# A change to a kernel

A Trainium2 kernel in Tile. Each change is traced through the code before it is run; then its result is given, and at the end why.

## The inputs

From the reference program:

~~~python
kernel_name = 'mk_xattn_ffn_d1_seqx_r8_0ba293'
~~~

The reference program's inputs, by name, type and shape:

~~~text
x: float32 [32, 64, 512]
ctx_4096: float32 [32, 64, 512]
L0_xattn_Wq: float32 [64, 64]
L0_xattn_bq: float32 [64]
L0_xattn_Wk: float32 [64, 64]
L0_xattn_bk: float32 [64]
L0_xattn_Wv: float32 [64, 64]
L0_xattn_bv: float32 [64]
L0_xattn_Wo: float32 [64, 64]
L0_xattn_bo: float32 [64]
L0_ffn_gate_w: int32 [512, 1792]
L0_ffn_gate_z: int32 [4, 1792]
L0_ffn_gate_s: float32 [4, 1792]
L0_ffn_up_w: int32 [512, 1792]
L0_ffn_up_z: int32 [4, 1792]
L0_ffn_up_s: float32 [4, 1792]
L0_ffn_down_w: int32 [1792, 512]
L0_ffn_down_z: int32 [14, 512]
L0_ffn_down_s: float32 [14, 512]
~~~

## The kernel

This version passes the check below.

~~~python
from contextlib import ExitStack
import concourse.bass as bass
import concourse.tile as tile
from concourse import mybir
from concourse.bass import ts
from concourse.masks import make_identity
from concourse._compat import with_exitstack
F32 = mybir.dt.float32
F32R = mybir.dt.float32r
I32 = mybir.dt.int32
U32 = mybir.dt.uint32
AF = mybir.ActivationFunctionType
ALU = mybir.AluOpType
AX = mybir.AxisListType
EPS = 1e-5
N_MAX = 4095.0
S_MIN, S_MAX = 2.0**-40, 2.0**40
@with_exitstack
def kernel_body(
    ctx: ExitStack,
    tc: tile.TileContext,
    x: bass.AP,
    ctx_4096: bass.AP,
    Wq: bass.AP,
    bq: bass.AP,
    Wk: bass.AP,
    bk: bass.AP,
    Wv: bass.AP,
    bv: bass.AP,
    Wo: bass.AP,
    bo: bass.AP,
    gate_w: bass.AP,
    gate_z: bass.AP,
    gate_s: bass.AP,
    up_w: bass.AP,
    up_z: bass.AP,
    up_s: bass.AP,
    down_w: bass.AP,
    down_z: bass.AP,
    down_s: bass.AP,
    out: bass.AP,
):
    nc = tc.nc
    B, D, L = x.shape
    I = gate_w.shape[1]
    P = 128
    NH, HD = 8, L // 8
    KT = L // P
    FC = I // P
    LC = L // P
    NPAIR = B // 2
    PB = 4
    NBLK = NPAIR // PB
    TB = PB * P
    LANES = 2
    SCALE = 1.0 / HD**0.5
    x_rows = x.rearrange("(n b) d l -> (b d) n l", b=2)
    c_rows = ctx_4096.rearrange("(n b) d l -> (b d) n l", b=2)
    o_rows = out.rearrange("(n b) d l -> (b d) n l", b=2)
    dram = ctx.enter_context(tc.tile_pool(name="dram", bufs=1, space=bass.MemoryType.DRAM))
    x1_dram = dram.tile([P, NPAIR, L], F32, name="x1_dram")
    nd_dram = dram.tile([P, FC, L], F32, name="nd_dram")
    keep = ctx.enter_context(tc.tile_pool(name="keep", bufs=1))
    flag = keep.tile([1, 1], I32, tag="flag", name="flag")
    ident = keep.tile([P, P], F32, tag="ident", name="ident")
    nhalf = keep.tile([P, 1], F32, tag="nhalf", name="nhalf")
    small = ctx.enter_context(tc.tile_pool(name="small", bufs=LANES))
    def layernorm(dst: bass.AP, src: bass.AP, name: str):
        st = small.tile([P, nc.vector.BN_STATS_DIM], F32, tag="st", name=f"st_{name}")
        mv = small.tile([P, nc.vector.BN_AGGR_DIM], F32, tag="mv", name=f"mv_{name}")
        rs = small.tile([P, 1], F32, tag="rs", name=f"rs_{name}")
        nc.vector.bn_stats(st, src)
        nc.vector.bn_aggr(mv, st)
        nc.vector.tensor_scalar(rs, mv[:, 1:2], EPS, None, ALU.add)
        nc.gpsimd.tensor_tensor(rs, rs, nhalf, ALU.pow)
        nc.vector.tensor_scalar(dst, src, mv[:, 0:1], rs, ALU.subtract, ALU.mult)
    with ExitStack() as fast:
        const = fast.enter_context(tc.tile_pool(name="const", bufs=1))
        rows = fast.enter_context(tc.tile_pool(name="rows", bufs=2))
        att = fast.enter_context(tc.tile_pool(name="att", bufs=LANES))
        blk = fast.enter_context(tc.tile_pool(name="blk", bufs=2))
        stage = fast.enter_context(tc.tile_pool(name="stage", bufs=4))
        hid = fast.enter_context(tc.tile_pool(name="hid", bufs=3))
        ps_gu = fast.enter_context(tc.tile_pool(name="ps_gu", bufs=4, space=bass.MemoryType.PSUM))
        ps_d = fast.enter_context(tc.tile_pool(name="ps_d", bufs=2, space=bass.MemoryType.PSUM))
        ps_at = fast.enter_context(tc.tile_pool(name="ps_at", bufs=2, space=bass.MemoryType.PSUM))
        xr, hTh, hTl = {}, {}, {}
        def load_rows(p: int):
            xr[p] = rows.tile([P, L], F32, tag="x", name=f"x_{p}", bufs=4)
            nc.sync.dma_start(xr[p], x_rows[:, p, :])
        for p in range(LANES):
            load_rows(p)
        make_identity(nc, ident)
        nc.gpsimd.memset(nhalf, -0.5)
        w_nat = att.tile([P, 4, P], F32, tag="eT", name="w_nat")
        nc.vector.memset(w_nat, 0.0)
        for i, w in enumerate((Wq, Wk, Wv, Wo)):
            for b in range(2):
                nc.scalar.dma_start(w_nat[ts(b, D), i, ts(b, D)], w)
        bqk = const.tile([P, 2, D], F32, tag="bqk", name="bqk")
        for i, bias in enumerate((bq, bk)):
            nc.scalar.dma_start(bqk[:, i, :], bias.partition_broadcast(P))
        bvo = const.tile([P, 2], F32, tag="bvo", name="bvo")
        for i, bias in enumerate((bv, bo)):
            for b in range(2):
                nc.scalar.dma_start(bvo[ts(b, D), i : i + 1], bias.unsqueeze(1))
        zf = const.tile([2 * KT, I], F32R, tag="zf", name="zf")
        zdf = const.tile([FC, L], F32R, tag="zdf", name="zdf")
        CW = 512
        wide = [(c, min(CW, I - c)) for c in range(0, I, CW)]
        for at, n in wide:
            zi = stage.tile([P, CW], U32, tag="w", name=f"zi_{at}").bitcast(I32)
            nc.scalar.dma_start(zi[0:KT, :n], gate_z[:, at : at + n])
            nc.scalar.dma_start(zi[KT : 2 * KT, :n], up_z[:, at : at + n])
            nc.scalar.copy(zf[:, at : at + n], zi[0 : 2 * KT, :n])
        zdi = stage.tile([P, CW], U32, tag="w", name="zdi").bitcast(I32)
        nc.scalar.dma_start(zdi[:FC, :], down_z)
        nc.scalar.copy(zdf, zdi[:FC, :])
        NS = KT * FC
        s_nat = const.tile([NS, 3, P], F32, tag="s_nat", name="s_nat")
        for m, s in enumerate((gate_s, up_s, down_s)):
            nc.scalar.dma_start(s_nat[:, m, :], s.rearrange("g (c p) -> (g c) p", p=P))
        pw = ps_gu.tile([P, 4, P], F32, tag="gu", name="pw")
        for i in range(4):
            nc.tensor.transpose(pw[:, i, :], w_nat[:, i, :], ident)
        w_bd = const.tile([P, 4, P], F32, tag="w_bd", name="w_bd")
        nc.vector.tensor_copy(w_bd, pw)
        WQ, WK, WV, WO = (w_bd[:, i, :] for i in range(4))
        kbds, vbds = [], []
        for i in range(LANES):
            k = const.tile([P, KT, 2, P], F32, tag=f"kbd{i}", name=f"kbd{i}")
            v = const.tile([P, KT, 2, P], F32, tag=f"vbd{i}", name=f"vbd{i}")
            nc.gpsimd.memset(k, 0.0)
            nc.gpsimd.memset(v, 0.0)
            kbds.append(k)
            vbds.append(v)
        pS = ps_gu.tile([P, 3, NS], F32, tag="gu", name="pS")
        for m in range(3):
            nc.tensor.transpose(pS[:, m, :], s_nat[:, m, :], ident[:NS, :NS])
        s_all = const.tile([P, 3, NS], F32, tag="s_all", name="s_all")
        s_inv = const.tile([P, 3, NS], F32, tag="s_inv", name="s_inv")
        s_q = const.tile([P, 3, NS], F32, tag="s_q", name="s_q")
        nc.vector.tensor_copy(s_all, pS)
        nc.vector.reciprocal(s_inv, s_all)
        nc.vector.tensor_copy(s_q, s_all)
        n = NS - FC
        nc.vector.tensor_tensor(
            s_q[:, 0:2, 0:n], s_all[:, 0:2, 0:n], s_inv[:, 0:2, FC:], ALU.mult
        )
        def gu_scale(m: int, g: int, f: int) -> bass.AP:
            return s_q[:, m, g * FC + f : g * FC + f + 1]
        def d_scale(f: int, l: int) -> bass.AP:
            return s_all[:, 2, f * LC + l : f * LC + l + 1]
        ng = const.tile([P, KT, I], F32R, tag="ng", name="ng")
        nu = const.tile([P, KT, I], F32R, tag="nu", name="nu")
        ident_r = const.tile([16, 16], F32R, tag="ident_r", name="ident_r")
        nc.vector.tensor_copy(ident_r, ident[0:16, 0:16])
        n_steps = 2 * KT * len(wide) + FC
        n_top = const.tile([P, n_steps], F32, tag="n_top", name="n_top")
        def integers(dst: bass.AP, w: bass.AP, z: bass.AP, r: int, n: int, idx: int, name: str):
            w_sb = stage.tile([P, CW], U32, tag="w", name=f"w_{name}")
            nc.sync.dma_start(w_sb[:, :n].bitcast(I32), w)
            pz = ps_at.tile([P, CW], F32, tag="at", name=f"pz_{name}")
            k = z.shape[0]
            nc.tensor.matmul(
                pz[:, :n], ident_r[0:k, r : r + 1].to_broadcast([k, P]), z, start=True, stop=True
            )
            nc.vector.tensor_tensor_reduce(
                dst,
                w_sb[:, :n],
                pz[:, :n],
                scale=1.0,
                scalar=0.0,
                op0=ALU.subtract,
                op1=ALU.max,
                accum_out=n_top[:, idx : idx + 1],
            )
        def weight_steps():
            idx = 0
            for at, n in wide:
                for g in range(KT):
                    for m, (dst, w) in enumerate(((ng, gate_w), (nu, up_w))):
                        c = slice(at, at + n)
                        integers(
                            dst[:, g, c], w[ts(g, P), c], zf[:, c], m * KT + g, n, idx, f"{m}_{g}_{at}"
                        )
                        idx += 1
                        yield
                for f in range(at // P, (at + n) // P):
                    nd = stage.tile([P, L], F32R, tag="nd", name=f"nd_{f}", bufs=2)
                    integers(nd, down_w[ts(f, P), :], zdf, f, L, idx, f"d_{f}")
                    nc.sync.dma_start(nd_dram[:, f, :], nd.bitcast(F32))
                    idx += 1
                    yield
        def attention(p: int):
            t, i = divmod(p, PB)
            lane = p % LANES
            kbd, vbd = kbds[lane], vbds[lane]
            ps, tag = (ps_gu, "gu") if t == 0 else (ps_at, "at")
            def bank(shape: list[int], name: str):
                return ps.tile(shape, F32, tag=tag, name=f"{name}_{p}")
            c_sb = att.tile([P, L], F32, tag="c", name=f"c_{p}")
            nc.sync.dma_start(c_sb, c_rows[:, p, :])
            if p + LANES < NPAIR:
                load_rows(p + LANES)
            xn = att.tile([P, L], F32, tag="xn", name=f"xn_{p}")
            layernorm(xn, xr[p], f"a{p}")
            yield
            qT = att.tile([P, KT, 2, D], F32, tag="qT", name=f"qT_{p}")
            pk = bank([P, KT, 2, D], "pk")
            for c in range(KT):
                nc.tensor.matmul(pk[:, c, :, :], c_sb[:, ts(c, P)], WK, start=True, stop=True)
            for h in range(2):
                nc.vector.tensor_tensor(
                    kbd[ts(h, HD), :, :, ts(h, HD)].rearrange("p c b d -> p (c b) d"),
                    pk[ts(h, HD), :, :, :].rearrange("p c b d -> p (c b) d"),
                    bqk[ts(h, HD), 1, :].unsqueeze(1).to_broadcast([HD, 2 * KT, D]),
                    ALU.add,
                )
            yield
            pq = bank([P, KT, 2, D], "pq")
            for c in range(KT):
                nc.tensor.matmul(pq[:, c, :, :], xn[:, ts(c, P)], WQ, start=True, stop=True)
            nc.vector.tensor_tensor(
                qT.rearrange("p c b d -> p (c b) d"),
                pq.rearrange("p c b d -> p (c b) d"),
                bqk[:, 0, :].unsqueeze(1).to_broadcast([P, 2 * KT, D]),
                ALU.add,
            )
            yield
            pv = bank([P, 2, KT, HD], "pv")
            c_heads = c_sb.rearrange("p (c h k) -> p c h k", h=2, k=HD)
            for b in range(2):
                for h in range(2):
                    nc.tensor.matmul(
                        pv[ts(h, D), b, :, :],
                        WV[:, ts(b, D)],
                        c_heads[:, :, h, :],
                        start=True,
                        stop=True,
                    )
            for h in range(2):
                nc.scalar.activation(
                    vbd[ts(h, D), :, :, ts(h, HD)].rearrange("p c b k -> p b c k"),
                    pv[ts(h, D), :, :, :],
                    AF.Identity,
                    bias=bvo[ts(h, D), 0:1],
                )
            yield
            pss = bank([P, NH, D], "pss")
            for c in range(KT):
                for b in range(2):
                    nc.tensor.matmul(
                        pss[ts(b, D), 2 * c : 2 * c + 2, :].rearrange("p h e -> p (h e)"),
                        qT[:, c, b, :],
                        kbd[:, c, b, :],
                        start=True,
                        stop=True,
                    )
            mx = small.tile([P, NH], F32, tag="mx", name=f"mx_{p}")
            sm = small.tile([P, NH], F32, tag="sm", name=f"sm_{p}")
            e_sb = att.tile([P, NH, D], F32, tag="e", name=f"e_{p}")
            nc.vector.tensor_reduce(mx, pss, AX.X, ALU.max)
            nc.vector.tensor_tensor(
                e_sb, pss, mx.unsqueeze(2).to_broadcast([P, NH, D]), ALU.subtract
            )
            nc.scalar.activation(e_sb, e_sb, AF.Exp, scale=SCALE)
            yield
            nc.vector.tensor_reduce(sm, e_sb, AX.X, ALU.add)
            nc.vector.reciprocal(sm, sm)
            nc.gpsimd.tensor_tensor(
                e_sb, e_sb, sm.unsqueeze(2).to_broadcast([P, NH, D]), ALU.mult
            )
            yield
            pe = bank([P, KT, P], "pe")
            e_2d = e_sb.rearrange("p h e -> p (h e)")
            for c in range(KT):
                nc.tensor.matmul(pe[:, c, :], e_2d[:, ts(c, P)], WO, start=True, stop=True)
            eT = att.tile([P, KT, P], F32, tag="eT", name=f"eT_{p}")
            nc.scalar.copy(eT, pe)
            yield
            po = bank([P, L], "po")
            for c in range(KT):
                for b in range(2):
                    nc.tensor.matmul(
                        po[ts(b, D), ts(c, P)],
                        eT[:, c, ts(b, D)],
                        vbd[:, c, b, :],
                        start=True,
                        stop=True,
                    )
            nc.vector.scalar_tensor_tensor(xr[p], po, bvo[:, 1:2], xr[p], ALU.add, ALU.add)
            nc.sync.dma_start(x1_dram[:, p, :], xr[p])
            xn2 = att.tile([P, L], F32, tag="xn", name=f"xn2_{p}")
            layernorm(xn2, xr[p], f"f{p}")
            yield
            ph = bank([P, KT, P], "ph")
            for c in range(KT):
                nc.tensor.transpose(ph[:, c, :], xn2[:, ts(c, P)], ident)
            hi, lo = hTh[t][:, :, ts(i, P)], hTl[t][:, :, ts(i, P)]
            nc.scalar.copy(hi, ph)
            nc.vector.tensor_tensor(lo, ph, hi.bitcast(F32), ALU.subtract)
        def attention_steps(t: int):
            hTh[t] = blk.tile([P, KT, TB], F32R, tag="hTh", name=f"hTh_{t}")
            hTl[t] = blk.tile([P, KT, TB], F32R, tag="hTl", name=f"hTl_{t}")
            waiting = [attention(p) for p in range(t * PB, (t + 1) * PB)]
            active = []
            while active or waiting:
                if not active:
                    active = [waiting.pop(0) for _ in range(LANES)]
                for g in list(active):
                    if next(g, g) is g:
                        active.remove(g)
                yield
        h_hi, h_lo, y_sb, nd_sb = {}, {}, {}, {}
        def scale_bank(engine, bank: bass.AP, by: bass.AP):
            if engine is nc.scalar:
                nc.scalar.activation(bank, bank, AF.Copy, scale=by)
            else:
                nc.vector.tensor_scalar(bank, bank, by, None, ALU.mult)
        def gate_up(t: int, f: int):
            hi, lo = hTh[t], hTl[t]
            name = f"{t}_{f}"
            pg = ps_gu.tile([P, TB], F32, tag="gu", name=f"pg_{name}")
            pu = ps_gu.tile([P, TB], F32, tag="gu", name=f"pu_{name}")
            for g in range(KT):
                for m, acc, w in ((0, pg, ng), (1, pu, nu)):
                    for half in (hi, lo):
                        nc.tensor.matmul(
                            acc,
                            w[:, g, ts(f, P)],
                            half[:, g, :],
                            start=(g == 0 and half is hi),
                            stop=(g == KT - 1 and half is lo),
                            skip_group_check=True,
                        )
                    by = gu_scale(m, g, f)
                    if g < KT - 1:
                        scale_bank(nc.vector if m and g == 0 and f % 2 else nc.scalar, acc, by)
                    elif m == 0:
                        g_sb = hid.tile([P, TB], F32, tag="g", name=f"g_{name}", bufs=2)
                        nc.scalar.activation(g_sb, acc, AF.Silu, scale=by)
                    else:
                        h_sb = hid.tile([P, TB], F32, tag="h", name=f"h_{name}", bufs=2)
                        nc.vector.scalar_tensor_tensor(h_sb, acc, by, g_sb, ALU.mult, ALU.mult)
                        hh = hid.tile([P, TB], F32R, tag="hh", name=f"hh_{name}")
                        hl = hid.tile([P, TB], F32R, tag="hl", name=f"hl_{name}")
                        nc.gpsimd.tensor_copy(hh, h_sb)
                        nc.gpsimd.tensor_tensor(hl, h_sb, hh.bitcast(F32), ALU.subtract)
                        h_hi[t, f], h_lo[t, f] = hh, hl
                yield
        def load_down(t: int, f: int):
            w = hid.tile([P, L], F32R, tag="wd", name=f"wd_{t}_{f}")
            nc.sync.dma_start(w.bitcast(F32), nd_dram[:, f, :])
            nd_sb[t, f] = w
        def down(t: int, f: int):
            for l in range(LC):
                if f == 0:
                    y_sb[t, l] = hid.tile([P, TB], F32, tag="y", name=f"y_{t}_{l}", bufs=2 * LC)
                y = y_sb[t, l]
                pd = ps_d.tile([P, TB], F32, tag="d", name=f"pd_{t}_{f}_{l}")
                w = nd_sb[t, f][:, ts(l, P)]
                nc.tensor.matmul(pd, w, h_hi[t, f], start=True, stop=False)
                nc.tensor.matmul(pd, w, h_lo[t, f], start=False, stop=True)
                by = d_scale(f, l)
                if f == 0:
                    nc.scalar.activation(y, pd, AF.Copy, scale=by)
                else:
                    nc.vector.scalar_tensor_tensor(y, pd, by, y, ALU.mult, ALU.add)
                yield
        def finish(t: int):
            for i in range(PB):
                p = t * PB + i
                r = rows.tile([P, L], F32, tag="r", name=f"r_{p}")
                nc.sync.dma_start(r, x1_dram[:, p, :])
                py = ps_at.tile([P, L], F32, tag="at", name=f"py_{p}")
                for l in range(LC):
                    nc.tensor.transpose(py[:, ts(l, P)], y_sb[t, l][:, ts(i, P)], ident)
                nc.vector.tensor_tensor(r, py, r, ALU.add)
                nc.sync.dma_start(o_rows[:, p, :], r)
                yield
        def advance(steps, n: int = 1):
            for _ in range(n):
                next(steps, None)
        def chain(*gens):
            for g in gens:
                yield from g
        weights = weight_steps()
        for i, _ in enumerate(attention_steps(0)):
            advance(weights, i % 2)
        def gu_chain(first: int):
            for n in range(first, NBLK * FC, 2):
                yield from gate_up(*divmod(n, FC))
        def d_chain():
            for n in range(NBLK * FC):
                yield from down(*divmod(n, FC))
        lanes = [gu_chain(0), gu_chain(1)]
        downs = d_chain()
        attend, finishing = iter(()), iter(())
        ROUNDS = 2 * FC
        LAG = 6
        AHEAD = 4
        done = object()
        for r in range(NBLK * ROUNDS + LAG):
            t, k = divmod(r, ROUNDS)
            if k == 0 and t + 1 < NBLK:
                attend = attention_steps(t + 1)
            if k == LAG and t > 0:
                finishing = finish(t - 1)
            n, odd = divmod(r - LAG + AHEAD, 2)
            if not odd and 0 <= n < NBLK * FC:
                load_down(*divmod(n, FC))
            next(lanes[0], done)
            if r >= 2:
                next(lanes[1], done)
            if r >= LAG:
                advance(downs, 2)
            advance(weights, 2)
            if k % 4 != 3:
                advance(attend)
            advance(finishing)
        for _ in finish(NBLK - 1):
            pass
        ok = const.tile([P, 4], F32, tag="ok", name="ok")
        s_abs = const.tile([P, 3 * NS], F32, tag="s_abs", name="s_abs")
        s_2d = s_all.rearrange("p m n -> p (m n)")
        nc.vector.tensor_scalar(s_abs, s_2d, -1.0, None, ALU.mult)
        nc.vector.tensor_tensor(s_abs, s_abs, s_2d, ALU.max)
        s_ok = const.tile([P, 3 * NS], F32, tag="s_ok", name="s_ok")
        nc.vector.tensor_scalar(s_ok, s_abs, S_MIN, None, ALU.is_ge)
        nc.vector.tensor_scalar(s_abs, s_abs, S_MAX, None, ALU.is_le)
        nc.vector.tensor_tensor(s_ok, s_ok, s_abs, ALU.mult)
        nc.vector.memset(ok, 1.0)
        nc.vector.tensor_reduce(ok[:, 0:1], s_ok, AX.X, ALU.min)
        top = const.tile([P, 1], F32, tag="top", name="top")
        nc.vector.tensor_reduce(top, n_top, AX.X, ALU.max)
        nc.vector.tensor_scalar(ok[:, 1:2], top, N_MAX, None, ALU.is_le)
        z_top = const.tile([2 * KT, 2], F32, tag="z_top", name="z_top")
        nc.vector.tensor_reduce(z_top[:, 0:1], zf.bitcast(F32), AX.X, ALU.max, apply_absolute_value=True)
        nc.vector.tensor_scalar(ok[: 2 * KT, 2:3], z_top[:, 0:1], N_MAX, None, ALU.is_le)
        zd_top = const.tile([FC, 1], F32, tag="zd_top", name="zd_top")
        nc.vector.tensor_reduce(zd_top, zdf.bitcast(F32), AX.X, ALU.max, apply_absolute_value=True)
        nc.vector.tensor_scalar(ok[:FC, 3:4], zd_top, N_MAX, None, ALU.is_le)
        nc.vector.tensor_reduce(top, ok, AX.X, ALU.min)
        ones = const.tile([P, 1], F32, tag="ones", name="ones")
        nc.vector.memset(ones, 1.0)
        p_ok = ps_at.tile([1, 1], F32, tag="at", name="p_ok")
        nc.tensor.matmul(p_ok, top, ones, start=True, stop=True)
        nc.vector.tensor_scalar(flag, p_ok, float(P), None, ALU.not_equal)
    with tc.If(nc.values_load(flag, min_val=0, max_val=1) != 0), ExitStack() as slow:
        const = slow.enter_context(tc.tile_pool(name="f_const", bufs=1))
        work = slow.enter_context(tc.tile_pool(name="f_work", bufs=2))
        ps = slow.enter_context(
            tc.tile_pool(name="f_ps", bufs=2, space=bass.MemoryType.PSUM)
        )
        wg = const.tile([P, KT, I], F32, tag="wg", name="f_wg")
        wu = const.tile([P, KT, I], F32, tag="wu", name="f_wu")
        wd = const.tile([P, FC, L], F32, tag="wd", name="f_wd")
        def dequantise(dst: bass.AP, w: bass.AP, z: bass.AP, s: bass.AP, n: int, name: str):
            w_sb = work.tile([P, CW], I32, tag="w", name=f"f_w_{name}")
            z_sb = work.tile([P, CW], I32, tag="z", name=f"f_z_{name}")
            s_sb = work.tile([P, CW], F32, tag="s", name=f"f_s_{name}")
            nc.sync.dma_start(w_sb[:, :n], w)
            nc.sync.dma_start(z_sb[:, :n], z.partition_broadcast(P))
            nc.sync.dma_start(s_sb[:, :n], s.partition_broadcast(P))
            nc.vector.tensor_tensor(dst, w_sb[:, :n], z_sb[:, :n], ALU.subtract)
            nc.vector.tensor_tensor(dst, dst, s_sb[:, :n], ALU.mult)
        for at, n in wide:
            c = slice(at, at + n)
            for g in range(KT):
                dequantise(wg[:, g, c], gate_w[ts(g, P), c], gate_z[g, c], gate_s[g, c], n, f"g{g}{at}")
                dequantise(wu[:, g, c], up_w[ts(g, P), c], up_z[g, c], up_s[g, c], n, f"u{g}{at}")
        for f in range(FC):
            dequantise(wd[:, f, :], down_w[ts(f, P), :], down_z[f, :], down_s[f, :], L, f"d{f}")
        for p in range(NPAIR):
            xp = work.tile([P, L], F32, tag="x", name=f"f_x_{p}")
            nc.sync.dma_start(xp, x1_dram[:, p, :])
            xn = work.tile([P, L], F32, tag="xn", name=f"f_xn_{p}")
            layernorm(xn, xp, f"s{p}")
            ph = ps.tile([P, KT, P], F32, tag="ph", name=f"f_ph_{p}")
            for c in range(KT):
                nc.tensor.transpose(ph[:, c, :], xn[:, ts(c, P)], ident)
            hT = work.tile([P, KT, P], F32, tag="hT", name=f"f_hT_{p}")
            nc.scalar.copy(hT, ph)
            h_sb = work.tile([P, FC, P], F32, tag="h", name=f"f_h_{p}")
            for f in range(FC):
                pg = ps.tile([P, 2, P], F32, tag="gu", name=f"f_gu_{p}_{f}")
                for m, w in enumerate((wg, wu)):
                    for k in range(KT):
                        nc.tensor.matmul(
                            pg[:, m, :], w[:, k, ts(f, P)], hT[:, k, :], start=(k == 0), stop=(k == KT - 1)
                        )
                g_sb = work.tile([P, P], F32, tag="g", name=f"f_g_{p}_{f}")
                nc.scalar.activation(g_sb, pg[:, 0, :], AF.Silu)
                nc.vector.tensor_tensor(h_sb[:, f, :], g_sb, pg[:, 1, :], ALU.mult)
            pd = ps.tile([P, L], F32, tag="pd", name=f"f_pd_{p}")
            for f in range(FC):
                nc.tensor.matmul(pd, h_sb[:, f, :], wd[:, f, :], start=(f == 0), stop=(f == FC - 1))
            nc.vector.tensor_tensor(xp, pd, xp, ALU.add)
            nc.sync.dma_start(o_rows[:, p, :], xp)
_INS = [
    "x",
    "ctx_4096",
    "L0_xattn_Wq",
    "L0_xattn_bq",
    "L0_xattn_Wk",
    "L0_xattn_bk",
    "L0_xattn_Wv",
    "L0_xattn_bv",
    "L0_xattn_Wo",
    "L0_xattn_bo",
    "L0_ffn_gate_w",
    "L0_ffn_gate_z",
    "L0_ffn_gate_s",
    "L0_ffn_up_w",
    "L0_ffn_up_z",
    "L0_ffn_up_s",
    "L0_ffn_down_w",
    "L0_ffn_down_z",
    "L0_ffn_down_s",
]
_OUTS = [((32, 64, 512), "float32")]
def kernel(**inputs):
    import numpy as _np
    import concourse.bacc as _bacc
    import concourse.tile as _tile
    from concourse import mybir as _mybir
    from concourse.bass_utils import run_bass_kernel_spmd as _run
    nc = _bacc.Bacc("TRN2", target_bir_lowering=False, num_devices=1)
    arrays, args = {}, []
    for name in _INS:
        a = _np.ascontiguousarray(inputs[name])
        arrays[f"in_{name}_dram"] = a
        args.append(
            nc.dram_tensor(
                f"in_{name}_dram", a.shape, _mybir.dt.from_np(a.dtype), kind="ExternalInput"
            ).ap()
        )
    for i, (shape, dtype) in enumerate(_OUTS):
        dt = _mybir.dt.from_np(_np.dtype(dtype))
        args.append(nc.dram_tensor(f"out_{i}_dram", shape, dt, kind="ExternalOutput").ap())
    with _tile.TileContext(nc) as tc:
        kernel_body(tc, *args)
    r = _run(nc, [arrays], core_ids=[0])
    got = tuple(r.results[0][f"out_{i}_dram"] for i in range(len(_OUTS)))
    return got[0]
~~~

## The check

Each version is built for the chip and then run in the instruction-level simulator with its race detector on. The run must end, and the outputs must be finite and agree with the reference within bounds. A version can fail by a data race, a semaphore race, a deadlock, NaN or inf, wrong values, a read of memory that it has not written, or a refusal by the build. The simulator fills memory that was never written with NaN and refuses most reads of bytes that still belong to an earlier tile. Tile gives a tile its slot at its first write; tiles of one tag take their slots in the order in which the code first writes them, while other ready work may be reordered; a deadlock over slots is found when the kernel is built.

## Change 1, to the kernel above

~~~diff
--- before.py
+++ after.py
@@ -126,14 +126,6 @@
         w_bd = const.tile([P, 4, P], F32, tag="w_bd", name="w_bd")
         nc.vector.tensor_copy(w_bd, pw)
         WQ, WK, WV, WO = (w_bd[:, i, :] for i in range(4))
-        kbds, vbds = [], []
-        for i in range(LANES):
-            k = const.tile([P, KT, 2, P], F32, tag=f"kbd{i}", name=f"kbd{i}")
-            v = const.tile([P, KT, 2, P], F32, tag=f"vbd{i}", name=f"vbd{i}")
-            nc.gpsimd.memset(k, 0.0)
-            nc.gpsimd.memset(v, 0.0)
-            kbds.append(k)
-            vbds.append(v)
         pS = ps_gu.tile([P, 3, NS], F32, tag="gu", name="pS")
         for m in range(3):
             nc.tensor.transpose(pS[:, m, :], s_nat[:, m, :], ident[:NS, :NS])
@@ -194,8 +186,6 @@
                     yield
         def attention(p: int):
             t, i = divmod(p, PB)
-            lane = p % LANES
-            kbd, vbd = kbds[lane], vbds[lane]
             ps, tag = (ps_gu, "gu") if t == 0 else (ps_at, "at")
             def bank(shape: list[int], name: str):
                 return ps.tile(shape, F32, tag=tag, name=f"{name}_{p}")
@@ -206,64 +196,57 @@
             xn = att.tile([P, L], F32, tag="xn", name=f"xn_{p}")
             layernorm(xn, xr[p], f"a{p}")
             yield
+            kT = att.tile([P, KT, 2, D], F32, tag="kT", name=f"kT_{p}")
             qT = att.tile([P, KT, 2, D], F32, tag="qT", name=f"qT_{p}")
-            pk = bank([P, KT, 2, D], "pk")
-            for c in range(KT):
-                nc.tensor.matmul(pk[:, c, :, :], c_sb[:, ts(c, P)], WK, start=True, stop=True)
-            for h in range(2):
+            v = att.tile([P, 2, KT, HD], F32, tag="v", name=f"v_{p}")
+            for dst, src, w, i, nm in ((kT, c_sb, WK, 1, "pk"), (qT, xn, WQ, 0, "pq")):
+                pp = bank([P, KT, 2, D], nm)
+                for c in range(KT):
+                    nc.tensor.matmul(pp[:, c, :, :], src[:, ts(c, P)], w, start=True, stop=True)
                 nc.vector.tensor_tensor(
-                    kbd[ts(h, HD), :, :, ts(h, HD)].rearrange("p c b d -> p (c b) d"),
-                    pk[ts(h, HD), :, :, :].rearrange("p c b d -> p (c b) d"),
-                    bqk[ts(h, HD), 1, :].unsqueeze(1).to_broadcast([HD, 2 * KT, D]),
+                    dst.rearrange("p c b d -> p (c b) d"),
+                    pp.rearrange("p c b d -> p (c b) d"),
+                    bqk[:, i, :].unsqueeze(1).to_broadcast([P, 2 * KT, D]),
                     ALU.add,
                 )
-            yield
-            pq = bank([P, KT, 2, D], "pq")
-            for c in range(KT):
-                nc.tensor.matmul(pq[:, c, :, :], xn[:, ts(c, P)], WQ, start=True, stop=True)
-            nc.vector.tensor_tensor(
-                qT.rearrange("p c b d -> p (c b) d"),
-                pq.rearrange("p c b d -> p (c b) d"),
-                bqk[:, 0, :].unsqueeze(1).to_broadcast([P, 2 * KT, D]),
-                ALU.add,
-            )
-            yield
-            pv = bank([P, 2, KT, HD], "pv")
+                yield
             c_heads = c_sb.rearrange("p (c h k) -> p c h k", h=2, k=HD)
-            for b in range(2):
-                for h in range(2):
+            pv = [bank([P, KT, HD], f"pv{b}") for b in range(2)]
+            for h in range(2):
+                for b in range(2):
                     nc.tensor.matmul(
-                        pv[ts(h, D), b, :, :],
-                        WV[:, ts(b, D)],
-                        c_heads[:, :, h, :],
+                        pv[b][ts(h, D), :, :],
+                        WV[ts(b, D), ts(b, D)],
+                        c_heads[ts(b, D), :, h, :],
                         start=True,
                         stop=True,
                     )
-            for h in range(2):
-                nc.scalar.activation(
-                    vbd[ts(h, D), :, :, ts(h, HD)].rearrange("p c b k -> p b c k"),
-                    pv[ts(h, D), :, :, :],
-                    AF.Identity,
-                    bias=bvo[ts(h, D), 0:1],
-                )
+            for b in range(2):
+                nc.scalar.activation(v[:, b, :, :], pv[b], AF.Identity, bias=bvo[:, 0:1])
             yield
-            pss = bank([P, NH, D], "pss")
+            pss = [bank([P, KT, D], f"ps{h}") for h in range(2)]
             for c in range(KT):
                 for b in range(2):
-                    nc.tensor.matmul(
-                        pss[ts(b, D), 2 * c : 2 * c + 2, :].rearrange("p h e -> p (h e)"),
-                        qT[:, c, b, :],
-                        kbd[:, c, b, :],
-                        start=True,
-                        stop=True,
-                    )
-            mx = small.tile([P, NH], F32, tag="mx", name=f"mx_{p}")
+                    for h in range(2):
+                        nc.tensor.matmul(
+                            pss[h][ts(b, D), c, :],
+                            qT[ts(h, HD), c, b, :],
+                            kT[ts(h, HD), c, b, :],
+                            start=True,
+                            stop=True,
+                        )
+            mx = small.tile([P, 2, KT], F32, tag="mx", name=f"mx_{p}")
             sm = small.tile([P, NH], F32, tag="sm", name=f"sm_{p}")
             e_sb = att.tile([P, NH, D], F32, tag="e", name=f"e_{p}")
-            nc.vector.tensor_reduce(mx, pss, AX.X, ALU.max)
-            nc.vector.tensor_tensor(
-                e_sb, pss, mx.unsqueeze(2).to_broadcast([P, NH, D]), ALU.subtract
-            )
+            e_heads = e_sb.rearrange("p (c h) e -> p c h e", h=2)
+            for h in range(2):
+                nc.vector.tensor_reduce(mx[:, h, :], pss[h], AX.X, ALU.max)
+                nc.vector.tensor_tensor(
+                    e_heads[:, :, h, :],
+                    pss[h],
+                    mx[:, h, :].unsqueeze(2).to_broadcast([P, KT, D]),
+                    ALU.subtract,
+                )
             nc.scalar.activation(e_sb, e_sb, AF.Exp, scale=SCALE)
             yield
             nc.vector.tensor_reduce(sm, e_sb, AX.X, ALU.add)
@@ -279,17 +262,21 @@
             eT = att.tile([P, KT, P], F32, tag="eT", name=f"eT_{p}")
             nc.scalar.copy(eT, pe)
             yield
-            po = bank([P, L], "po")
+            po = [bank([P, KT, HD], f"po{h}") for h in range(2)]
+            x_heads = xr[p].rearrange("p (c h k) -> p c h k", h=2, k=HD)
             for c in range(KT):
                 for b in range(2):
-                    nc.tensor.matmul(
-                        po[ts(b, D), ts(c, P)],
-                        eT[:, c, ts(b, D)],
-                        vbd[:, c, b, :],
-                        start=True,
-                        stop=True,
-                    )
-            nc.vector.scalar_tensor_tensor(xr[p], po, bvo[:, 1:2], xr[p], ALU.add, ALU.add)
+                    for h in range(2):
+                        nc.tensor.matmul(
+                            po[h][ts(b, D), c, :],
+                            eT[ts(h, D), c, ts(b, D)],
+                            v[ts(h, D), b, c, :],
+                            start=True,
+                            stop=True,
+                        )
+            for h in range(2):
+                x_h = x_heads[:, :, h, :]
+                nc.vector.scalar_tensor_tensor(x_h, po[h], bvo[:, 1:2], x_h, ALU.add, ALU.add)
             nc.sync.dma_start(x1_dram[:, p, :], xr[p])
             xn2 = att.tile([P, L], F32, tag="xn", name=f"xn2_{p}")
             layernorm(xn2, xr[p], f"f{p}")
~~~

### Trace

**Step 1. The diff, hunk by hunk.**
- Hunk 1: removes `kbds`/`vbds` (four const tiles of 4 KiB per partition) and their GpSimd zero memsets.
- Hunk 2: removes `lane` and the `kbd, vbd` lookup.
- Hunk 3: adds `kT` and `v` in `att`. K and Q are folded into one loop `for dst, src, w, i, nm in ...`. `pv` becomes two banks indexed by b, and `pss` two banks indexed by h. `mx` becomes `[P, 2, KT]`, and `e_sb` is written through `e_heads`.
- Hunk 4: `po` becomes two banks indexed by h, and the residual add goes through `x_heads` in two halves.

Shapes: L=512, D=64, HD=64, KT=4, NPAIR=16, PB=4, NBLK=4, TB=512.

**Step 2. Removed block.** Does anything still name `kbd` or `vbd`? The scores now read `kT` and the output product reads `v`. Both are written over their full extent, `kT` by one add over 128 partitions and `v[:, b, :, :]` for b=0,1. The zeros served only the block-diagonal operands. SBUF loses 16 KiB and gains two slots each of 2 KiB for `kT` and `v`, so it shrinks.

**Step 3. K and Q values.** For `kT`: `src[:, ts(c, P)]` is 128x128, `w` is WK, and the output `pp[:, c, :, :]` has 128 columns, so four chunks give 512 fp32, one bank. Bias `bqk[:, 1, :]` is broadcast to [P, 8, 64]. For `qT`: xn, WQ and index 0. These match the old numbers. `dst`, `src`, `w` and `nm` are not read later in the generator. The loop also binds `i`; that is taken up in step 9.

**Step 4. pv: row tiles and banks.** Operands `WV[ts(b, D), ts(b, D)]` and `c_heads[ts(b, D), :, h, :]` start on partition 64b, and the output starts on 64h. The Trainium skill's PSUM page warns that two TensorE writes from different row tiles into one bank × quadrant collide. Bank `pv[b]` receives only row tile b:
- trip 1: h0 b0 into pv[0] partitions 0-63
- trip 2: h0 b1 into pv[1] partitions 0-63
- trip 4: h1 b1 into pv[1] partitions 64-127

Two row tiles never meet in a bank. N is 4·64=256. The dropped rows of WV were the zero block, so values hold. Each ACT read covers all partitions of its bank, which both h trips wrote.

**Step 5. pss.** `pss[h]` gets only row tile h from `qT[ts(h, HD), ...]` and `kT[ts(h, HD), ...]`. First trip c0 b0 h0 writes pss[0][0:64, 0, :]; a middle one, c2 b0 h1, writes pss[1][0:64, 2, :]; the last, c3 b1 h1, writes pss[1][64:128, 3, :]. Each bank is fully covered. Every group is start and stop together, so clearing has-written bits destroys no partial sum. The reduce gives `mx[:, h, :]` [P, 4]. `e_heads[:, :, h, :]` is head 2c+h, the old order. The subtract has one PSUM input, which VectorE permits.

**Step 6. po and the residual.** `eT[ts(h, D), c, ts(b, D)]` and `v[ts(h, D), b, c, :]` both start at 64h, and the bank is `po[h]`: again one row tile per bank. The result lands at column 128c+64h+k of `xr[p]`, the old place. The two halves are disjoint and together cover 512 columns before the `x1_dram` DMA and the layernorm.

**Step 7. Could the extra PSUM tiles jam?** For t>0, tag "at" has 2 slots, shared with pz and py. Take pv: pv[0] takes a slot and pv[1] needs the other, held by some earlier tile of the tag, such as a pz, py or pp. Each such tile is written and read before its generator yields, so its reader lies earlier in program order and needs nothing from pv. pv[0]'s reader needs trip 3, which may follow trip 2 on the PE; trip 2 waits only on the earlier tile. No cycle. The first writes of pss and po also come in order 0, 1. For t=0 the tag is "gu" with 4 slots, and the same reasoning applies.

**Step 8. SBUF slots.** Tags `kT` and `v` have 2 slots. `active` takes two pairs and refills only when both have ended. v_2 is first written after the reads of v_0 in code order, so it waits on nothing later.

**Step 9. The rebinding of `i`.** Is the outer `i` still needed after the loop? The head of the generator is `t, i = divmod(p, PB)`. The new loop's tuples carry 1 for K and 0 for Q, so after it `i == 0` for every p. The tail still runs `hi, lo = hTh[t][:, :, ts(i, P)], hTl[t][:, :, ts(i, P)]`. Nothing between the loop and this line assigns `i` again. In the old text, the inner loops used only c, h and b.

By hand for t=0:
- p=0: wanted i=0, gets 0, writes columns 0:128
- p=1: wanted 1, gets 0, writes 0:128 again
- p=2: wanted 2, gets 0, writes 0:128
- p=3: wanted 3, gets 0, writes 0:128

Columns 128:512 of `hTh_0` and `hTl_0` have no writer anywhere: the only writers are `nc.scalar.copy(hi, ph)` and the subtract into `lo`. The rewrites of 0:128 are overlaps that Tile orders, so they are no race.

**Step 10. The reader.** `gate_up(0, 0)` issues a matmul with `half[:, g, :]`, all 512 columns, into `pg`. Tag `hTh` in pool `blk` has two slots and hTh_0 is its first tile. The pool is opened while the others stay open, so no earlier tile used those bytes. They are memory never written and hold the simulator's NaN. Each moving column makes its own output column, so pg columns 128:512 become NaN. These pass through Silu, `h_sb`, `down` and `y_sb` to the outputs of pairs 1, 2 and 3. Blocks t=2 and 3 reuse the slots of hTh_0 and hTh_1, whose columns 128:512 have no writer either, but block 0's matmuls come before that.

**Step 11. Can the build catch it?** Shapes are unchanged and `ts(0, 128)` is in range. Tile's access history simply finds no writer for those columns; no printed line shows a build check for this.

**Step 12. Weighing.** The attention rewrite holds for banks, row tiles, slots and values. The certain fault is the clobbered `i`, which leaves three quarters of each `hTh`/`hTl` unwritten. On every schedule it is first met in block 0, where fresh memory supplies NaN to the gate and up matmuls. The same fault could be named as a read of unwritten memory (G). Because fresh bytes are NaN-filled rather than refused, the forecast is NaN along the way, with G next.

Verdict before the run: it produces NaN or inf (chance of passing: 2 in 100).

### Result

The version read memory that it had not written, or went out of bounds.

~~~text
RuntimeError: Attempt to read data for sbuf tensor hTh_0_170 (id: 30) accessed memory that's partially uninitialized
~~~

## Trying a fix

Step 9 found this fault: the loop over `kT` and `qT` rebinds `i`, leaving 0. The message names `hTh_0_170` as partially uninitialized, which is the tile of step 10, where only columns 0:128 have a writer. One repair is to keep `i` from `divmod(p, PB)` alive until the `hi, lo` line.

~~~diff
--- before.py
+++ after.py
@@ -200,5 +200,5 @@
             qT = att.tile([P, KT, 2, D], F32, tag="qT", name=f"qT_{p}")
             v = att.tile([P, 2, KT, HD], F32, tag="v", name=f"v_{p}")
-            for dst, src, w, i, nm in ((kT, c_sb, WK, 1, "pk"), (qT, xn, WQ, 0, "pq")):
+            for dst, src, w, bi, nm in ((kT, c_sb, WK, 1, "pk"), (qT, xn, WQ, 0, "pq")):
                 pp = bank([P, KT, 2, D], nm)
                 for c in range(KT):
@@ -207,5 +207,5 @@
                     dst.rearrange("p c b d -> p (c b) d"),
                     pp.rearrange("p c b d -> p (c b) d"),
-                    bqk[:, i, :].unsqueeze(1).to_broadcast([P, 2 * KT, D]),
+                    bqk[:, bi, :].unsqueeze(1).to_broadcast([P, 2 * KT, D]),
                     ALU.add,
                 )
~~~

With the bias index under its own name, the four pairs of a block write columns 0:128, 128:256, 256:384 and 384:512 of `hTh` and `hTl`, so every column has a writer. No tile, slot or instruction is added. The remaining risk is a second fault behind the first, in the half-array matmuls or in two live banks under the two-slot tag "at". The banks are separated by row tile and the slot order has no cycle, so a pass is likely. Chance of passing: 88 in 100.

The patched version passed the check.

The run confirms that giving the bias index its own name cures the fault, for the simulator only, since the patched version was not run on a chip. The patch adds no order and gives up neither an overlap nor any part of the change. Both edits were tested together and belong together. Another place to mend is the `hi, lo` line, with `ts(p % PB, P)` in place of `ts(i, P)`.

## Why change 1 failed

The deciding rule is Python's scoping, seen in the code: a `for` target is an ordinary local of the generator and keeps its last value after the loop. Before the change no attention loop used the name of the pair's place as its target, and that alone protected the late slice.

By the code a chip would be harmed too (not run): three of each block's four pairs would get their FFN term from leftover SBUF bytes, and the first pair's columns would hold the last one's data.

The trace in hindsight. The forecast before the run of change 1 was wrong about the outcome: it named NaN, while the run stopped at a read of unwritten memory. The cause was right, and step 9 decided it.

Step 12 is false in "fresh bytes are NaN-filled rather than refused": the simulator refused the read. For the same reason step 10's "pg columns 128:512 become NaN" did not happen.

The result settles the doubt of step 11, since the build let the version through. The patched version keeps the split banks of steps 4 to 7 and passes the check, which bears out those steps for the simulator only.

To carry over. When a change adds a loop inside a function, here a generator, check each new loop variable against names bound earlier and read after the loop, here the slice index `i`; then check that the slices written still cover all that a later whole-tile read takes.
